# A change to a kernel

A Trainium2 kernel in raw Bass. Each change is traced through the code before it is run; then its result is given, and at the end why.

## The inputs

The reference program's inputs, by name, type and shape:

~~~text
L0_attn_hidden_states: float32 [4, 512, 512]
L0_attn_q_weight: float32 [512, 512]
L0_attn_q_scale: float32 [512]
L0_attn_k_weight: float32 [128, 512]
L0_attn_k_scale: float32 [128]
L0_attn_v_weight: float32 [128, 512]
L0_attn_v_scale: float32 [128]
L0_attn_o_weight: float32 [512, 512]
L0_attn_o_scale: float32 [512]
L0_ffn_w1: float32 [1792, 512]
L0_ffn_mean_w1: float32 [1792, 512]
L0_ffn_w2: float32 [512, 1792]
L0_ffn_mean_w2: float32 [512, 1792]
L0_ffn_w3: float32 [1792, 512]
L0_ffn_mean_w3: float32 [1792, 512]
~~~

## The kernel

This version passes the check below. Parts that the changes do not touch are left out, as marked.

~~~python
import numpy as np
import concourse.bass as bass
from concourse import mybir
from contextlib import ExitStack
FP32 = mybir.dt.float32
FP32R = mybir.dt.float32r
BF16 = mybir.dt.bfloat16
I32 = mybir.dt.int32
I8 = mybir.dt.int8
ALU = mybir.AluOpType
ACT = mybir.ActivationFunctionType
AX = mybir.AxisListType
P = 128
BATCH, SEQ, HID = 4, 512, 512
HEADS, KV_HEADS = 32, 8
HEAD_DIM = HID // HEADS
REP = HEADS // KV_HEADS
GROUPS = BATCH * KV_HEADS
INTER = 1792
KT = HID // P
TT = SEQ // P
NT = BATCH * TT
IT = INTER // P
QT, KTILE, VTILE, OT = 0, 4, 5, 6
WTILES = 10
BIT_IN = 768
EPS = 1e-5
# ... lines 28 to 35 stand in the diff
def settle(eng):
    eng.nop(nofuse=True)
Y_RING = 4
RING = 4
class Chain:
    def __init__(self, eng, sem):
        self.eng, self.sem, self.base, self.k, self.saved = eng, sem, 0, 0, 0
    def link(self, ins):
        ins.then_inc(self.sem, 1)
        self.k += 1
        self.eng.wait_ge(self.sem, self.base + self.k)
    def enter(self, i, per):
        self.saved, self.per = self.base + self.k, per
        self.base, self.k = self.saved + i * per, 0
    def leave(self, times):
        assert self.k == self.per, (self.k, self.per)
        self.base, self.k = self.saved + times * self.per, 0
def decoder_layer(nc, x, q_w, q_s, k_w, k_s, v_w, v_s, o_w, o_s, w1, m1, w2, m2, w3, m3, out):
    ctx = ExitStack()
    def sem(name):
        return ctx.enter_context(nc.semaphore(name))
    def sems(name, n):
        return [sem(f"{name}{i}") for i in range(n)]
# ... lines 59 to 65 stand in the diff
    x1_dram = nc.dram_tensor("residual", [NT, P, HID], FP32, kind="Internal").ap()
    keep = region(ctx)
    ident = keep("ident", [P, P])
    ident16 = keep("ident16", [P, P], BF16)
    half = keep("minus_half", [P, NT])
    ones = keep("ones", [P, P])
    signs_o = keep("signs_o", [P, KT, HID], FP32R)
    fac_row = keep("fac_row", [P, 2, KT, P])
    dsum = keep("dsum", [P, 3, IT])
    dtot = keep("dtot", [P, 3])
# ... lines 76 to 80 left out
    v_sb = mid("v_sb", [P, GROUPS, TT, HEAD_DIM])
    with ExitStack() as scope:
        sb = region(scope)
        x_sb = sb("x_sb", [P, NT, HID])
        w_sgn = sb("w_sgn", [P, WTILES, HID], BF16)
        w_nat = sb("w_nat", [P, WTILES, HID])
        signs = sb("signs_qkv", [P, KT, BIT_IN], FP32R)
        scl = sb("scl", [P, WTILES])
        wstat = sb("wstat", [P, 6, WTILES])
        stats = sb("stats", [P, NT, 6])
        mv = sb("mv", [P, NT, 2])
        ve = sb("ve", [P, NT])
        rstd = sb("rstd", [P, NT])
        xn = [sb(f"xn{p}", [P, TT, HID]) for p in range(2)]
        xh = [sb(f"xh{p}", [P, KT, SEQ], FP32R) for p in range(2)]
        xl = [sb(f"xl{p}", [P, KT, SEQ], FP32R) for p in range(2)]
        yq = [w_nat[:, n, :] for n in range(Y_RING)]
        q_hi = sb("q_hi", [P, 5, SEQ], FP32R)
        q_lo = sb("q_lo", [P, 5, SEQ], FP32R)
        g_mask = [sb(f"g_mask{p}", [P, SEQ], I32) for p in range(2)]
# ... lines 101 to 108 stand in the diff
        probs = [sb(f"probs{s}", [P, REP, SEQ]) for s in range(TT)]
        u_sb = [sb(f"u_sb{s}", [P, SEQ]) for s in range(2)]
    until_c.close()
    late = region(ctx)
    wh = [late(f"wh{p}", [P, 2, HID], FP32R) for p in range(2)]
    wl = [late(f"wl{p}", [P, 2, HID], FP32R) for p in range(2)]
    dh = [late(f"dh{p}", [P, HID], FP32R) for p in range(2)]
    dl = [late(f"dl{p}", [P, HID], FP32R) for p in range(2)]
    w1T = late("w1T", [P, IT, HID])
    w3T = late("w3T", [P, IT, HID])
    w2T = late("w2T", [P, IT, HID])
    fxh = late("fxh", [P, KT, SEQ], FP32R)
    fxl = late("fxl", [P, KT, SEQ], FP32R)
    an = late("an", [P, TT, HID])
    ah = late("ah", [P, KT, SEQ], FP32R)
    al = late("al", [P, KT, SEQ], FP32R)
    x1 = late("x1", [P, TT, HID])
    oy = late("oy", [P, SEQ])
    o_mask = late("o_mask", [P, SEQ], I32)
    o_alt = late("o_alt", [P, SEQ])
# ... lines 129 to 133 left out
    with ExitStack() as scope:
        sb = region(scope)
        sgn = sb("sgn", [P, IT, 3, HID], I8)
    with ExitStack() as scope:
        sb = region(scope)
        gate = sb("gate", [P, SEQ])
        hh = [sb(f"hh{p}", [P, SEQ], FP32R) for p in range(2)]
        hl = [sb(f"hl{p}", [P, SEQ], FP32R) for p in range(2)]
        res = sb("res", [P, TT, HID])
    psum = ctx.enter_context(nc.psum_tensor("psum", [P, 8, 512], FP32))
    BANK = [psum[:, i, :] for i in range(8)]
    x_in = sems("x_in", BATCH)
# ... lines 146 to 159 left out
    xh_ok = sems("xh_ok", 2)
    xl_ok = sems("xl_ok", 2)
    q_mm = sem("q_mm")
    yq_ok = sem("yq_ok")
    mask_ok = sem("mask_ok")
    yg_ok = sem("yg_ok")
    qh_ok = sem("qh_ok")
    ql_ok = sem("ql_ok")
    part_out = sems("part_out", 5)
    vT_mm = sem("vT_mm")
# ... lines 170 to 176 stand in the diff
    s_max = sem("s_max")
    mT_ok = sem("mT_ok")
    sh_hi = sem("sh_hi")
    sh_lo = sem("sh_lo")
    shift_in = sems("shift_in", 4)
    t_mm = sem("t_mm")
    exp_ok = sem("exp_ok")
    pv_mm = sem("pv_mm")
    u_ok = sem("u_ok")
    u_out = sems("u_out", 2)
# ... lines 187 to 230 left out
    WEIGHT_SETS = ((QT, 4), (KTILE, 2), (OT, 4))
    LAST_G = GROUPS - 1
# ... lines 233 to 237 left out
    S_AHEAD = 14
    S_USES = GROUPS * 8
    SUMS_STEP = (0, 3)
    ATTENDED_STEP = (2, 0)
    SPLIT_STEP = (2, 1)
    MEANS_STEP = (2, 1)
    PROJECT_STEPS = [(2, 2), (2, 3), (3, 0), (3, 1)]
    NORM_TILES = (1, 2)
    MEAN_BANK = 0
    def att_bank(b, n):
        return n if isinstance(b, int) else 6 + n % 2
# ... lines 249 to 270 stand in the diff
        sp.wait_ge(fac_out, 16)
        sp.dma_start(fac_row[:].rearrange("p a t c -> p a (t c)"),
                     fac_dram[:, OT:].rearrange("a w p -> a (w p)").unsqueeze(0).to_broadcast([P, 2, KT * P])
                     ).then_inc(fac_in, 16)
        with sp.Fori(0, 2) as i:
            for p in range(2):
                b = 2 * i + p
# ... lines 278 to 283 stand in the diff
                                dst = q_dram[bass.ds(g, 1), part].rearrange("o d j t -> (o j) d t")
# ... lines 285 to 307 stand in the diff
                sp.dma_start(dst[:, k, :], sources[k][bass.ds(e * P, P), :]).then_inc(done, 16)
            sp.dma_start(dst[:, 2, :].rearrange("p (t c) -> p t c", c=P),
                         sources[2][:, bass.ds(e * P, P)].rearrange("(t p) c -> p t c", p=P)).then_inc(done, 16)
        def load_sums(b):
            settle(sp)
            for k in range(KT):
                sp.dma_start(sums[2 * REP * TT * k:2 * REP * TT * (k + 1)],
                             u_dram[bass.ds(b, 1), k, :, HEAD_DIM, :].rearrange("o r (q t) -> (o r) q t", q=TT)
                             ).then_inc(sums_in, 16)
        def load_batch(b):
            sp.dma_start(x1[:], x[bass.ds(b, 1)].rearrange("o (t p) c -> (o p) t c", p=P)).then_inc(x_again, 16)
            for kt in range(KT):
                sp.dma_start(an[:, kt, :], u_dram[bass.ds(b, 1), kt].rearrange("o r c t -> (o r) c t")[:, 0:HEAD_DIM, :]
                             ).then_inc(an_in, 16)
        def load_reciprocals(b):
            sp.wait_ge(rec_ok, b + 1)
            settle(sp)
            sp.dma_start(rec_dram[bass.ds(b, 1)].rearrange("o h (q t) -> (o h q) t", q=TT), sums[:]).then_inc(rec_out, 16)
            sp.wait_ge(rec_out, 16 * (b + 1))
            settle(sp)
            for kt in range(KT):
                heads = rec_dram[bass.ds(b, 1), 2 * REP * kt:2 * REP * (kt + 1), :].rearrange("o h t -> (o h) t")
                sp.dma_start(al[:, kt, :].bitcast(FP32), heads.unsqueeze(1).to_broadcast([2 * REP, HEAD_DIM, SEQ])
                             ).then_inc(an_in, 16)
        def sp_steps(i, first=False, last=False):
            for s in range(4):
                g = 4 * i + s
                if s % 2 == 0 and not last:
                    h = s // 2
                    if not first:
                        sp.wait_ge(fsum_ok, 3 * (2 * i + h - 1))
                        sp.wait_ge(fsgn_ok, 3 * (2 * i + h - 1))
                        settle(sp)
                    load_tile(2 * i + h, wn[h], (w1, w3, w2), fw_in[h])
                    load_tile(2 * i + h, mn[h], (m1, m3, m2), fw_in[h])
                if not (last and s > 0):
                    positive(sp, t_mm, 16 * g)
                    load_group(sp, g + 3, (s + 3) % 4, slot_in[(s + 3) % 4])
# ... lines 346 to 350 left out
                    load_sums(0)
                    load_batch(0)
                if last and s == 1:
                    load_reciprocals(0)
                if last and s >= 2:
                    if s == 2:
                        sp.wait_ge(fsum_ok, 3 * IT)
                        sp.wait_ge(fsgn_ok, 3 * IT)
                    for e in range(2 * (s - 2), 2 * (s - 1)):
                        load_tile(e, stage[e], (m1, m3, m2), m_in[e])
# ... lines 361 to 367 stand in the diff
        def store_residual(b):
            sp.wait_ge(x1_ok, 4 * (b + 1))
            settle(sp)
            sp.dma_start(x1_dram[bass.ds(4 * b, 4)].rearrange("t p c -> p t c"), x1[:]).then_inc(x1_out, 16)
        for e in range(RING, IT):
            sp.wait_ge(wT_mm, 3 * (e - RING + 1))
            load_tile(e, stage[e % RING], (m1, m3, m2), m_in[e % RING])
        store_residual(0)
        for p in range(2):
            sp.wait_ge(u_out[p], 16 * GROUPS // 2)
        def finish_batch(b):
            settle(sp)
            sp.wait_ge(x1_out, 16 * (b + 1))
            settle(sp)
            sp.dma_start(res[:], x1_dram[bass.ds(4 * b, TT)].rearrange("t p c -> p t c")).then_inc(res_in, 16)
            for t in range(TT):
                sp.wait_ge(res_ok, CREDIT + 4 * b + t + 1)
                settle(sp)
                sp.dma_start(out[bass.ds(b, 1), t * P:(t + 1) * P, :].rearrange("o p c -> (o p) c"),
                             res[:, t, :]).then_inc(out_done, 16)
        sp.wait_ge(wT_mm, 3 * IT)
        with sp.Fori(0, BATCH - 1) as b:
            load_sums(b + 1)
            sp.wait_ge(x2T_mm, 4 * (b + 1))
            settle(sp)
            sp.wait_ge(x1_out, 16 * (b + 1))
            settle(sp)
            sp.wait_ge(xn2_ok, 4 * (b + 1))
            settle(sp)
            sp.wait_ge(o_mm, 4 * (b + 1))
            settle(sp)
# ... lines 399 to 403 left out
            settle(sp)
        finish_batch(BATCH - 1)
        sp.wait_ge(out_done, 64 * BATCH)
    @block.gpsimd
    def _(pool):
        nc.gpsimd.memset(ident[:], 0.0).then_inc(const_ok, 1)
        pool.wait_ge(const_ok, 1)
        nc.gpsimd.affine_select(out=ident[:], in_=ident[:], compare_op=ALU.not_equal, fill=1.0, base=0,
                                pattern=[[-1, P]], channel_multiplier=1).then_inc(const_ok, 1)
        pool.wait_ge(const_ok, 2)
        nc.gpsimd.tensor_copy(ident16[:], ident[:]).then_inc(const_ok, 1)
        nc.gpsimd.memset(half[:], -0.5).then_inc(const_ok, 1)
        nc.gpsimd.memset(ones[:], 1.0).then_inc(const_ok, 1)
        pool.wait_ge(const_ok, 5)
        pool.wait_ge(stat_ch, 2 * NT + 1)
        nc.gpsimd.tensor_tensor(rstd[:], ve[:], half[:], ALU.pow).then_inc(rstd_ok, 1)
# ... lines 420 to 449 stand in the diff
        def pool_steps(i, first=False, last=False):
            for s in range(4):
                g = 4 * i + s
                if s % 2 == 1 and not last:
                    h = s // 2
                    pool.wait_ge(vs_ok, g + 1)
                    settle(pool)
# ... lines 457 to 474 stand in the diff
            pool.wait_ge(ve2_ok, b + 1)
            nc.gpsimd.tensor_tensor(rstd2[:], ve2[:], half[:, 0:TT], ALU.pow).then_inc(rstd2_ok, 1)
        norm_factor(0)
        def split_down(b, e, src, parity):
            n = IT * b + e
            pool.wait_ge(d_mm, CREDIT + n - 1)
            settle(pool)
            nc.gpsimd.tensor_copy(dh[parity][:], w2T[:, bass.ds(src, 1), :].rearrange("p o c -> p (o c)")
                                  ).then_inc(dh_ok, 1)
        pool.wait_ge(wT_ok, 3 * IT)
        with pool.Fori(0, BATCH - 1) as b:
# ... lines 486 to 490 left out
        with pool.Fori(0, IT // 2) as i:
            for p in range(2):
                split_down(BATCH - 1, 2 * i + p, 2 * i + p, p)
    @block.scalar
    def _(act):
        act.nop(nofuse=True).then_inc(silu_ok, CREDIT)
        act.nop(nofuse=True).then_inc(yq_ok, CREDIT)
        def load_weight(src, t0, tiles, done):
            act.dma_start(w_nat[:, t0:t0 + tiles, :], src.rearrange("(t p) c -> p t c", p=P)).then_inc(done, 16)
# ... lines 500 to 503 left out
        for src, t0, tiles in ((q_s, QT, 4), (k_s, KTILE, 1), (v_s, VTILE, 1), (o_s, OT, 4)):
            act.dma_start(scl[:, t0:t0 + tiles], src.rearrange("(t p) -> p t", p=P),
                          allow_slow_non_contiguous=True).then_inc(scl_in, 16)
        for n, (t0, tiles) in enumerate(WEIGHT_SETS):
            act.wait_ge(wstat_ok, n + 1)
            for m in range(t0, t0 + tiles):
                nc.scalar.activation(w_sgn[:, m, :], w_nat[:, m, :], ACT.Sign,
                                     scale=wstat[:, 2, m:m + 1]).then_inc(sgn_ok, 1)
            for m in range(t0, t0 + tiles):
                act.wait_ge(sgnT_ok, m + 1)
                dst = signs[:, :, m * P:(m + 1) * P] if m < OT else signs_o[:, :, (m - OT) * P:(m - OT + 1) * P]
                src = BANK[m % 4].bitcast(BF16)[:, 0:HID].rearrange("p (t c) -> p t c", c=P)
                nc.scalar.activation(dst, src, ACT.Copy).then_inc(signs_ok, 1)
        act.wait_ge(wstat_ok, 5)
        def scale_tile(b, m, slot):
            n = MT * b + m
            act.wait_ge(q_mm, n + 1)
            act.wait_ge(yg_ok, CREDIT + n + 1 - Y_RING)
# ... lines 522 to 528 stand in the diff
            nc.scalar.activation(v_sb[:, bass.ds(KV_HEADS * b, KV_HEADS), :, :],
                                 BANK[7].rearrange("p (t h d) -> p h t d", t=TT, d=HEAD_DIM), ACT.Copy).then_inc(v_ok, 1)
        with act.Fori(0, 2) as i:
            for p in range(2):
                for kt in range(KT):
                    act.wait_ge(xT_ok[p], CREDIT + 4 * i + kt + 1)
                    nc.scalar.activation(xh[p][:, kt, :], BANK[kt], ACT.Copy).then_inc(xh_ok[p], 1)
            for p in range(2):
                b = 2 * i + p
                for m in range(MT):
# ... lines 539 to 544 left out
        act.wait_ge(v_ok, BATCH)
        def hi_attended(b, kt):
            act.wait_ge(aT_ok, 4 * b + kt + 1)
            positive(act, o_mm, 4 * b)
            nc.scalar.activation(ah[:, kt, :], an[:, kt, :], ACT.Copy).then_inc(ah_ok, 1)
        def hi_norm(b, kt):
            act.wait_ge(x2T_mm, 4 * b + kt + 1)
            positive(act, u_mm, IT * b)
            nc.scalar.activation(fxh[:, kt, :], BANK[norm_bank(b, kt)], ACT.Copy).then_inc(fxh_ok, 1)
        def act_steps(i, first=False, last=False):
            base = 4 * i
# ... lines 556 to 568 stand in the diff
                        for k in range(KT):
                            hi_attended(0, k)
                    if s % 2 == 1 and kt > 0 and not last:
                        e = 2 * i + s // 2
                        act.wait_ge(fd_ok, e + 1)
                        nc.scalar.activation(sgn[:, bass.ds(e, 1), kt - 1, :].rearrange("p o c -> p (o c)"),
                                             wn[s // 2][:, kt - 1, :], ACT.Sign).then_inc(fsgn_ok, 1)
        def copy_u(g, s, reused):
            act.wait_ge(pv_mm, 4 * g + 4)
            if reused is not None:
# ... lines 579 to 585 stand in the diff
        def weights_out(e):
            for k, dst in enumerate((w1T, w3T, w2T)):
                act.wait_ge(wT_mm, 3 * e + k + 1)
                nc.scalar.activation(dst[:, e, :], BANK[3 * (e % 2) + k], ACT.Copy).then_inc(wT_ok, 1)
        for p in range(2):
            act.wait_ge(u_out[p], 16 * GROUPS // 2)
        for e in range(IT - 1):
            weights_out(e)
            if e + 1 in NORM_TILES:
                n = 2 * NORM_TILES.index(e + 1)
# ... lines 596 to 598 left out
        def hi_gate_up(n, src, parity):
            if n is not None:
                act.wait_ge(u_mm, n - 1)
            for k, w in enumerate((w1T, w3T)):
                nc.scalar.activation(wh[parity][:, k, :], w[:, bass.ds(src, 1), :].rearrange("p o c -> p (o c)"),
                                     ACT.Copy).then_inc(wh_ok, 1)
        def act_tile(b, e, nxt, p):
# ... lines 606 to 608 left out
            nc.scalar.activation(gate[:], BANK[GATE], ACT.Silu).then_inc(silu_ok, 1)
# ... lines 610 to 617 left out
        with act.Fori(0, BATCH - 1) as b:
# ... lines 619 to 624 left out
        with act.Fori(0, IT // 2 - 1) as i:
            for p in range(2):
                act_tile(BATCH - 1, 2 * i + p, 2 * i + p + 2, p)
        for e in range(IT - 2, IT):
            act_tile(BATCH - 1, e, None, e % 2)
    @block.vector
    def _(dve):
        dve.nop(nofuse=True).then_inc(h_ok, CREDIT)
        dve.nop(nofuse=True).then_inc(yg_ok, CREDIT)
        dve.nop(nofuse=True).then_inc(ql_ok, CREDIT)
        dve.nop(nofuse=True).then_inc(xl_ok[0], CREDIT)
        dve.nop(nofuse=True).then_inc(xl_ok[1], CREDIT)
        dve.nop(nofuse=True).then_inc(hl_ok, CREDIT)
        dve.nop(nofuse=True).then_inc(res_ok, CREDIT)
# ... lines 639 to 644 left out
        def weight_scales(n):
            t0, tiles = WEIGHT_SETS[n]
            c = slice(t0, t0 + tiles)
            dve.wait_ge(w_in[n], (16, 32, 16)[n])
            chain.link(v.tensor_reduce(wstat[:, 0, c], w_nat[:, c, :], AX.X, ALU.add, apply_absolute_value=True))
# ... lines 650 to 670 left out
        def norm(i, p):
            for t in range(TT):
                tile = 4 * (2 * i + p) + t
                dve.wait_ge(xT_ok[p], CREDIT + 4 * i)
                v.tensor_scalar(xn[p][:, t, :], x_sb[:, bass.ds(tile, 1), :].rearrange("p o c -> p (o c)"),
                                mv[:, bass.ds(tile, 1), 0:1].rearrange("p o c -> p (o c)"),
                                rstd[:, bass.ds(tile, 1)], ALU.subtract, ALU.mult).then_inc(xn_ok[p], 1)
        def guard(b, m, slot):
# ... lines 679 to 689 left out
            settle(dve)
# ... lines 691 to 693 left out
            v.tensor_tensor(q_lo[:, m, :], g_alt[m % 2][:], q_hi[:, m, :].bitcast(FP32), ALU.subtract).then_inc(ql_ok, 1)
        with dve.Fori(0, 2) as i:
            for p in range(2):
                norm(i, p)
            for p in range(2):
                for kt in range(KT):
                    dve.wait_ge(xh_ok[p], 4 * i + kt + 1)
                    v.tensor_tensor(xl[p][:, kt, :], BANK[kt], xh[p][:, kt, :].bitcast(FP32),
                                    ALU.subtract).then_inc(xl_ok[p], 1)
            for p in range(2):
# ... lines 704 to 719 stand in the diff
                                   ALU.max, ALU.subtract).then_inc(sh_lo, 1)
        def invert_sums(b):
            dve.wait_ge(sums_in, 64 * (b + 1))
            v.reciprocal(sums[:], sums[:]).then_inc(rec_ok, 1)
        def attended(b, kt):
            if kt == 0:
                dve.wait_ge(an_in, 128 * (b + 1))
            v.tensor_tensor(an[:, kt, :], an[:, kt, :], al[:, kt, :].bitcast(FP32), ALU.mult).then_inc(aT_ok, 1)
        def lo_attended(b, kt):
            dve.wait_ge(ah_ok, 4 * b + kt + 1)
            v.tensor_tensor(al[:, kt, :], an[:, kt, :], ah[:, kt, :].bitcast(FP32), ALU.subtract).then_inc(al_ok, 1)
        def lo_norm(b, kt):
            dve.wait_ge(fxh_ok, 4 * b + kt + 1)
            v.tensor_tensor(fxl[:, kt, :], BANK[norm_bank(b, kt)], fxh[:, kt, :].bitcast(FP32), ALU.subtract
                            ).then_inc(fxl_ok, 1)
        def residual(b, t, chain):
# ... lines 736 to 738 left out
            v.tensor_tensor(y, BANK[att_bank(b, t)], row[0], ALU.mult).then_inc(oy_ok, 1)
# ... lines 740 to 744 left out
            settle(dve)
# ... lines 746 to 751 left out
        def second_norm(b, chain):
            settle(dve)
# ... lines 754 to 764 left out
        def weight_means():
            dve.wait_ge(fac_in, 16)
            dve.wait_ge(fsum_ok, 3 * IT)
            v.tensor_reduce(dtot[:], dsum[:], AX.X, ALU.add).then_inc(dtot_ok, 1)
            dve.wait_ge(ctot_mm, 1)
            v.tensor_scalar(coeff[:], BANK[MEAN_BANK][:, 0:3], 1.0 / (INTER * HID), None, ALU.mult).then_inc(coeff_ok, 1)
        def dve_steps(i, first=False, last=False):
            base = 4 * i
            for s in range(4):
                g = base + s
                for kt in range(TT):
                    for a in range(2):
                        nn = 8 * s + 2 * kt + a + S_AHEAD
                        if not (last and nn >= 32):
                            maxima(base, nn)
                        if s % 2 == 1 and kt != 2 and a == 1 and not last:
                            k = min(kt, 2)
                            dve.wait_ge(fd_ok, 2 * i + s // 2 + 1)
                            v.tensor_reduce(dsum[:, k, bass.ds(2 * i + s // 2, 1)], wn[s // 2][:, k, :], AX.X, ALU.add,
# ... lines 784 to 790 stand in the diff
                    if last and (s, kt) == MEANS_STEP:
                        weight_means()
                    if last and (s, kt) == ATTENDED_STEP:
                        for k in range(KT):
                            attended(0, k)
                    if last and (s, kt) == SPLIT_STEP:
                        for k in range(KT):
                            lo_attended(0, k)
                    if last and (s, kt) in PROJECT_STEPS:
                        residual(0, PROJECT_STEPS.index((s, kt)), c_chain)
        for nn in range(S_AHEAD):
            maxima(0, nn)
# ... lines 803 to 809 stand in the diff
        dve.wait_ge(coeff_ok, 1)
        dve.wait_ge(fsgn_ok, 3 * IT)
        for e in range(IT):
            slot = e % RING
            dve.wait_ge(m_in[slot], 48 * (e // RING + 1))
            for k in range(3):
                v.scalar_tensor_tensor(stage[slot][:, k, :], sgn[:, e, k, :], coeff[:, k:k + 1], stage[slot][:, k, :],
                                       ALU.mult, ALU.add).then_inc(w_ok, 1)
            if e in NORM_TILES:
                n = 2 * NORM_TILES.index(e)
                lo_norm(0, n)
                lo_norm(0, n + 1)
        def lo_gate_up(done, src, parity):
            for k, w in enumerate((w1T, w3T)):
                dve.wait_ge(wh_ok, done + k + 1)
                v.tensor_tensor(wl[parity][:, k, :], w[:, bass.ds(src, 1), :].rearrange("p o c -> p (o c)"),
                                wh[parity][:, k, :].bitcast(FP32), ALU.subtract).then_inc(wl_ok, 1)
        def dve_tile(b, e, src, nxt, p):
# ... lines 828 to 830 left out
            v.tensor_tensor(gate[:], gate[:], BANK[UP], ALU.mult).then_inc(h_ok, 1)
# ... lines 832 to 834 left out
            v.tensor_tensor(dl[p][:], w2T[:, bass.ds(src, 1), :].rearrange("p o c -> p (o c)"),
# ... lines 836 to 838 left out
        def results(b):
            dve.wait_ge(d_mm, CREDIT + IT * (b + 1))
            dve.wait_ge(res_in, 16 * (b + 1))
            for t in range(TT):
                v.tensor_tensor(res[:, t, :], BANK[DOWN + t], res[:, t, :], ALU.add).then_inc(res_ok, 1)
        for p in range(2):
            lo_gate_up(2 * p, p, p)
        with dve.Fori(0, BATCH - 1) as b:
# ... lines 847 to 862 left out
            c_chain.leave(BATCH - 1)
        with dve.Fori(0, IT // 2 - 1) as i:
            for p in range(2):
                dve_tile(BATCH - 1, 2 * i + p, 2 * i + p, 2 * i + p + 2, p)
        for e in range(IT - 2, IT):
            dve_tile(BATCH - 1, e, e, None, e % 2)
        results(BATCH - 1)
    @block.tensor
    def _(pe):
        pe.nop(nofuse=True).then_inc(d_mm, CREDIT)
        pe.nop(nofuse=True).then_inc(vT_mm, CREDIT)
        pe.nop(nofuse=True).then_inc(xT_ok[0], CREDIT)
        pe.nop(nofuse=True).then_inc(xT_ok[1], CREDIT)
        mm, tr = nc.tensor.matmul, nc.tensor.transpose
        pe.wait_ge(const_ok, 5)
        for m in range(WTILES):
            pe.wait_ge(sgn_ok, m + 1)
            positive(pe, signs_ok, m - 3)
            for kt in range(KT):
                last = tr(BANK[m % 4].bitcast(BF16)[:, kt * P:(kt + 1) * P], w_sgn[:, m, kt * P:(kt + 1) * P], ident16[:])
            last.then_inc(sgnT_ok, 1)
        pe.wait_ge(signs_ok, WTILES)
        def transpose_values_in(b):
            pe.wait_ge(yg_ok, CREDIT + MT * (b + 1))
            for t in range(TT):
                last = tr(BANK[7][:, t * P:(t + 1) * P], g_alt[1][:, t * P:(t + 1) * P], ident[:])
            last.then_inc(vT_mm, 1)
        with pe.Fori(0, 2) as i:
            for p in range(2):
                pe.wait_ge(xn_ok[p], 4 * (i + 1))
                for kt in range(KT):
                    pe.wait_ge(xl_ok[1 - p], CREDIT + 4 * (i + p - 1) + kt + 1)
                    for t in range(TT):
                        last = tr(BANK[kt][:, t * P:(t + 1) * P], xn[p][:, t, kt * P:(kt + 1) * P], ident[:])
                    last.then_inc(xT_ok[p], 1)
            for p in range(2):
                b = 2 * i + p
                pe.wait_ge(xl_ok[p], CREDIT + 4 * (i + 1))
                for m in range(MT):
                    pe.wait_ge(yq_ok, CREDIT + MT * b + m - 2)
                    w = slice(m * P, (m + 1) * P)
                    for kt in range(KT):
                        mm(BANK[4 + m % 3], signs[:, kt, w], xh[p][:, kt, :], start=(kt == 0), stop=False)
                        last = mm(BANK[4 + m % 3], signs[:, kt, w], xl[p][:, kt, :], start=False, stop=(kt == KT - 1))
                    last.then_inc(q_mm, 1)
                    if p == 1 and m == 1:
                        transpose_values_in(b - 1)
# ... lines 910 to 942 stand in the diff
            if kt == 0:
                pe.wait_ge(vs_ok, g + 1)
                positive(pe, u_ok, g)
            for j in range(REP):
                last = mm(psum[32 * j:32 * j + 32, 6, :], v_slot[s % 2][:, kt, :], probs[kt][:, j, :],
                          start=(kt == 0), stop=(kt == TT - 1))
            last.then_inc(pv_mm, 1)
        def project(b, t):
            if t == 0:
                pe.wait_ge(al_ok, 4 * (b + 1))
                positive(pe, fxl_ok, 4 * b)
            if t >= 2 and not isinstance(b, int):
                pe.wait_ge(oy_ok, 4 * b + t - 1)
            for kt in range(KT):
                mm(BANK[att_bank(b, t)], ah[:, kt, t * P:(t + 1) * P], signs_o[:, kt, :], start=(kt == 0), stop=False)
                last = mm(BANK[att_bank(b, t)], al[:, kt, t * P:(t + 1) * P], signs_o[:, kt, :],
                          start=False, stop=(kt == KT - 1))
            last.then_inc(o_mm, 1)
        def transpose_norm(b, kt):
# ... lines 962 to 964 left out
            if kt >= 2:
                if isinstance(b, int):
                    pe.wait_ge(fxl_ok, kt - 1)
                else:
                    pe.wait_ge((silu_ok, h_ok)[kt - 2], CREDIT + IT * b)
            for t in range(TT):
                last = tr(BANK[norm_bank(b, kt)][:, t * P:(t + 1) * P], an[:, t, kt * P:(kt + 1) * P], ident[:])
            last.then_inc(x2T_mm, 1)
        def pe_steps(i, first=False, last=False):
            for s in range(4):
# ... lines 975 to 998 stand in the diff
                        mm(BANK[MEAN_BANK][:, 0:3], ones[:], dtot[:], start=True, stop=True).then_inc(ctot_mm, 1)
                        pe.wait_ge(coeff_ok, 1)
                    if last and (s, kt) in PROJECT_STEPS:
                        project(0, PROJECT_STEPS.index((s, kt)))
        for nn in range(S_AHEAD):
            scores(0, nn)
# ... lines 1005 to 1011 stand in the diff
        pe.wait_ge(u_ok, GROUPS)
        for e in range(IT):
            for k in range(3):
                pe.wait_ge(w_ok, 3 * e + k + 1)
                if e == 1 and k == 0:
                    pe.wait_ge(oy_ok, TT)
                if e >= 2:
                    pe.wait_ge(wT_ok, 3 * (e - 2) + k + 1)
                for t in range(TT):
                    last = tr(BANK[3 * (e % 2) + k][:, t * P:(t + 1) * P], stage[e % RING][:, k, t * P:(t + 1) * P], ident[:])
                last.then_inc(wT_mm, 1)
            if e + 1 in NORM_TILES:
                n = 2 * NORM_TILES.index(e + 1)
# ... lines 1025 to 1027 left out
        def three(o, lhs_hi, lhs_lo, rhs_hi, rhs_lo, first, final):
            mm(o, lhs_hi, rhs_hi, start=first, stop=False)
            mm(o, lhs_hi, rhs_lo, start=False, stop=False)
            return mm(o, lhs_lo, rhs_hi, start=False, stop=final)
        def gate_up(n, p, start=None):
            for k, (bank, used, done) in enumerate(((GATE, silu_ok, g_mm), (UP, h_ok, u_mm))):
                pe.wait_ge(wl_ok, 2 * n + k + 1)
                pe.wait_ge(used, CREDIT + n)
                for kt in range(KT):
                    c = slice(kt * P, (kt + 1) * P)
                    last = three(BANK[bank], wh[p][:, k, c], wl[p][:, k, c], fxh[:, kt, :], fxl[:, kt, :],
                                 kt == 0, kt == KT - 1)
                last.then_inc(done, 1)
        def down(n, p, first, final):
            pe.wait_ge(dl_ok, n + 1)
            pe.wait_ge(hl_ok, CREDIT + n + 1)
            for t in range(TT):
                c = slice(t * P, (t + 1) * P)
                last = three(BANK[DOWN + t], hh[p][:, c], hl[p][:, c], dh[p][:], dl[p][:], first, final)
            last.then_inc(d_mm, 1)
        with pe.Fori(0, BATCH - 1) as b:
# ... lines 1049 to 1060 left out
        n = IT * (BATCH - 1)
        pe.wait_ge(fxl_ok, 4 * BATCH)
        gate_up(n, 0)
        gate_up(n + 1, 1)
        pe.wait_ge(res_ok, CREDIT + 4 * (BATCH - 1))
        down(n, 0, True, False)
        with pe.Fori(1, IT // 2) as i:
# ... lines 1068 to 1070 left out
        down(IT * BATCH - 1, 1, False, True)
# ... lines 1072 to 1075 left out
_OUTS = [((BATCH, SEQ, HID), "float32")]
def kernel(**inputs):
# ... lines 1078 to 1083 left out
    for name in _INS:
        a = _np.ascontiguousarray(inputs[name])
        arrays[f"in_{name}_dram"] = a
        args.append(nc.dram_tensor(f"in_{name}_dram", a.shape, _mybir.dt.from_np(a.dtype), kind="ExternalInput").ap())
    for i, (shape, dtype) in enumerate(_OUTS):
        dt = _mybir.dt.from_np(_np.dtype(dtype))
        args.append(nc.dram_tensor(f"out_{i}_dram", shape, dt, kind="ExternalOutput").ap())
# ... lines 1091 to 1093 left out
~~~

## The check

Each version is built for the chip and then run in the instruction-level simulator with its race detector on. The run must end, and the outputs must be finite and agree with the reference within bounds. A version can fail by a data race, a semaphore race, a deadlock, NaN or inf, wrong values, a read of memory that it has not written, or a refusal by the build. The simulator fills memory that was never written with NaN and refuses most reads of bytes that still belong to an earlier tile.

## Change 1, to the kernel above

~~~diff
--- before.py
+++ after.py
@@ -28,8 +28,11 @@
 FLT_MAX = float(np.finfo(np.float32).max)
 GUARD = 1e6
 SHIFT_MAX = 3e38
-STACK = 96
-SHIFT_ROW = 64
+ROWS = 3 * HEAD_DIM
+SHIFTED = ROWS + 2
+HALF = 64
+J_ORDER = (0, 2, 1, 3)
+RING3 = (4, 5, 7)
 def positive(eng, sem, value):
     if not isinstance(value, int) or value > 0:
         eng.wait_ge(sem, value)
@@ -59,7 +62,7 @@
     def region(scope):
         return lambda name, shape, dt=FP32: scope.enter_context(nc.sbuf_tensor(name, shape, dt))
     q_dram = nc.dram_tensor("q_parts", [GROUPS, 2, HEAD_DIM, REP, SEQ], FP32, kind="Internal").ap()
-    k_dram = nc.dram_tensor("k_stack", [GROUPS, 4 * HEAD_DIM, SEQ], FP32, kind="Internal").ap()
+    k_dram = nc.dram_tensor("k_stack", [GROUPS, ROWS, SEQ], FP32, kind="Internal").ap()
     fac_dram = nc.dram_tensor("factors", [2, WTILES, P], FP32, kind="Internal").ap()
     u_dram = nc.dram_tensor("weighted_values", [BATCH, KT, 2 * REP, 2 * HEAD_DIM, SEQ], FP32, kind="Internal").ap()
     rec_dram = nc.dram_tensor("reciprocals", [BATCH, HEADS, SEQ], FP32, kind="Internal").ap()
@@ -101,8 +104,9 @@
         g_alt = [sb(f"g_alt{p}", [P, SEQ]) for p in range(2)]
     with ExitStack() as scope:
         sb = region(scope)
-        q_slot = [sb(f"q_slot{s}", [STACK, REP, SEQ], FP32R) for s in range(4)]
-        k_slot = [sb(f"k_slot{s}", [STACK, SEQ], FP32R) for s in range(4)]
+        q_slot = [sb(f"q_slot{s}", [P, 2, SEQ], FP32R) for s in range(4)]
+        sb("below_k", [P, 4, 2, SEQ])
+        k_slot = [sb(f"k_slot{s}", [P, SEQ], FP32R) for s in range(4)]
         v_slot = [sb(f"v_slot{s}", [P, TT, 32]) for s in range(2)]
         nmx = [sb(f"nmx{s}", [P, REP * TT]) for s in range(2)]
         shift = [sb(f"shift{s}", [REP * TT, 2, P], FP32R) for s in range(2)]
@@ -170,7 +174,6 @@
     v_ok = sem("v_ok")
     first_in = sems("first_in", 3)
     slot_in = sems("slot_in", 4)
-    cleared = sem("cleared")
     slot_init = sem("slot_init")
     vs_ok = sem("vs_ok")
     s_mm = sem("s_mm")
@@ -249,22 +252,44 @@
     def norm_bank(b, n):
         return (6, 7, 6, 7)[n] if isinstance(b, int) else (6, 7, GATE, UP)[n]
     block = ctx.enter_context(nc.Block())
+    SLOT_LOADS = 8 * 16
+    PART_STORES = (64, 64, 64, 64, 48)
     def load_group(eng, g, s, done):
-        for copy in range(2):
-            eng.dma_start(q_slot[s][32 * copy:32 * copy + 32].bitcast(FP32),
-                         q_dram[bass.ds(g, 1)].rearrange("o l d j t -> (o l d) j t")
-                         ).then_inc(done, 16)
-        eng.dma_start(k_slot[s][0:SHIFT_ROW].bitcast(FP32),
-                     k_dram[bass.ds(g, 1)].rearrange("o r t -> (o r) t")).then_inc(done, 16)
+        for h in range(2):
+            rows = q_slot[s][HALF * h:HALF * h + ROWS].bitcast(FP32)
+            parts = q_dram[g, :, :, 2 * h:2 * h + 2, :]
+            for copy in range(2):
+                eng.dma_start(rows[HEAD_DIM * copy:HEAD_DIM * (copy + 1)], parts[0]).then_inc(done, 16)
+            eng.dma_start(rows[2 * HEAD_DIM:ROWS], parts[1]).then_inc(done, 16)
+            eng.dma_start(k_slot[s][HALF * h:HALF * h + ROWS].bitcast(FP32), k_dram[g]).then_inc(done, 16)
+    ring_users = [("max", 0)]
+    for g in range(GROUPS):
+        for kt in range(TT):
+            ring_users += [("score", g, kt, j) for j in J_ORDER[:3]]
+            if kt == 1 and g < LAST_G:
+                ring_users.append(("max", g + 1))
+            ring_users.append(("score", g, kt, J_ORDER[3]))
+    ring_place = {user: n for n, user in enumerate(ring_users)}
+    def ring_bank(user):
+        return RING3[ring_place[user] % len(RING3)]
+    def score_number(g, kt, j):
+        return 16 * g + 4 * kt + J_ORDER.index(j)
+    def ring_free(eng, user):
+        n = ring_place[user] - len(RING3)
+        if n < 0:
+            return
+        before = ring_users[n]
+        if before[0] == "max":
+            eng.wait_ge(sh_lo, before[1] + 1)
+        else:
+            eng.wait_ge(exp_ok, score_number(*before[1:]) + 1)
     @block.sync
     def _(sp):
         for b in range(BATCH):
             sp.dma_start(x_sb[:, b * TT:(b + 1) * TT, :],
                          x[b].rearrange("(t p) c -> p t c", p=P)).then_inc(x_in[b], 16)
         for m in range(5):
-            sp.nop(nofuse=True).then_inc(part_out[m], 64)
-        for s in range(3):
-            sp.nop(nofuse=True).then_inc(slot_in[s], 48)
+            sp.nop(nofuse=True).then_inc(part_out[m], PART_STORES[m])
         sp.wait_ge(wstat_ok, 5)
         sp.dma_start(fac_dram.rearrange("a w p -> p a w"), wstat[:, 3:5, :],
                      allow_slow_non_contiguous=True).then_inc(fac_out, 16)
@@ -278,6 +303,7 @@
                 for m in range(5):
                     for part, (src, ready) in enumerate(((q_hi, qh_ok), (q_lo, ql_ok))):
                         sp.wait_ge(ready, (0, CREDIT)[part] + 5 * b + m + 1)
+                        settle(sp)
                         if m < 4:
                             for half_tile in range(2):
                                 g = 8 * b + 2 * m + half_tile
@@ -285,23 +311,24 @@
                                 rows = src[64 * half_tile:64 * half_tile + 64, m, :].bitcast(FP32)
                                 sp.dma_start(dst, rows).then_inc(part_out[m], 16)
                         else:
-                            for copy in range(2):
-                                r = (2 * part + copy) * HEAD_DIM
+                            for r in ((HEAD_DIM, 2 * HEAD_DIM), (0,))[part]:
                                 dst = k_dram[bass.ds(8 * b, 8), r:r + HEAD_DIM, :]
                                 sp.dma_start(dst, src[:, m, :].bitcast(FP32)).then_inc(part_out[m], 16)
         def load_shift(g, s):
             for part, ready in enumerate((sh_hi, sh_lo)):
                 sp.wait_ge(ready, g + 1)
-                sp.dma_start(q_slot[s][SHIFT_ROW + part:SHIFT_ROW + part + 1].bitcast(FP32).rearrange("o j (t c) -> o (j t) c", c=P),
-                             shift[s % 2][:, part, :].bitcast(FP32)).then_inc(shift_in[s], 16)
+                for h in range(2):
+                    r = HALF * h + ROWS + part
+                    sp.dma_start(q_slot[s][r:r + 1].bitcast(FP32).rearrange("o j (t c) -> o (j t) c", c=P),
+                                 shift[s % 2][8 * h:8 * h + 8, part, :].bitcast(FP32)).then_inc(shift_in[s], 16)
         def store_values(g, s):
             sp.wait_ge(u_ok, g + 1)
             sp.dma_start(u_dram.rearrange("b k r c t -> (b k r c) t")[bass.ds(P * g, P)], u_sb[s % 2][:]
                          ).then_inc(u_out[s % 2], 16)
         sp.wait_ge(v_ok, BATCH)
         for m in range(5):
-            sp.wait_ge(part_out[m], (BATCH + 1) * 64)
-        sp.wait_ge(slot_init, 14)
+            sp.wait_ge(part_out[m], (BATCH + 1) * PART_STORES[m])
+        sp.wait_ge(slot_init, 10)
         load_shift(0, 0)
         def load_tile(e, dst, sources, done):
             for k in range(2):
@@ -361,7 +388,7 @@
                 if not (first and s == 0):
                     store_values(g - 1, s + 3)
         sp_steps(0, first=True)
-        with sp.Fori(1, GROUPS // 4 - 1) as i:
+        for i in range(1, GROUPS // 4 - 1):
             sp_steps(i)
         sp_steps(GROUPS // 4 - 1, last=True)
         store_values(LAST_G, 3)
@@ -420,30 +447,22 @@
         pool.wait_ge(sgnT_ok, WTILES)
         pool.wait_ge(rstd_ok, 1)
         for s in range(4):
-            nc.gpsimd.memset(k_slot[s][SHIFT_ROW:STACK].bitcast(FP32), 0.0).then_inc(slot_init, 1)
-        pool.wait_ge(slot_init, 4)
+            for h in range(2):
+                nc.gpsimd.memset(k_slot[s][HALF * h + 32:HALF * h + HALF].bitcast(FP32), 1.0).then_inc(slot_init, 1)
+        pool.wait_ge(slot_init, 8)
         for s in range(2):
             nc.gpsimd.memset(v_slot[s][:, :, HEAD_DIM:], 1.0).then_inc(slot_init, 1)
-        pool.wait_ge(slot_init, 6)
-        for s in range(4):
-            nc.gpsimd.memset(k_slot[s][SHIFT_ROW:SHIFT_ROW + 2].bitcast(FP32), 1.0).then_inc(slot_init, 1)
         pool.wait_ge(slot_init, 10)
         for p in range(2):
             pool.wait_ge(xn_ok[p], 8)
-        for s in range(4):
-            nc.gpsimd.memset(q_slot[s][SHIFT_ROW:STACK].bitcast(FP32), 0.0).then_inc(slot_init, 1)
         for m in range(5):
-            pool.wait_ge(part_out[m], 2 * 64)
+            pool.wait_ge(part_out[m], 2 * PART_STORES[m])
         for g in range(3):
             load_group(nc.gpsimd, g, g, first_in[g])
-        def clear_shift(g, s):
-            settle(pool)
-            nc.gpsimd.memset(q_slot[s][SHIFT_ROW:SHIFT_ROW + 2].bitcast(FP32), 0.0).then_inc(cleared, 1)
         def fill_values(g, s):
             settle(pool)
             nc.gpsimd.tensor_copy(v_slot[s][:, :, 0:HEAD_DIM],
                                   v_sb[:, bass.ds(g, 1), :, :].rearrange("p o t d -> p (o t) d")).then_inc(vs_ok, 1)
-        pool.wait_ge(slot_init, 14)
         pool.wait_ge(v_ok, BATCH)
         fill_values(0, 0)
         fill_values(1, 1)
@@ -457,18 +476,12 @@
                     pool.wait_ge(fw_in[h], 96 * (i + 1))
                     nc.gpsimd.tensor_tensor(wn[h][:], wn[h][:], mn[h][:], ALU.subtract).then_inc(fd_ok, 1)
                     pool.wait_ge(fd_ok, 2 * i + h + 1)
-                if not (first and s == 0):
-                    if not (last and s > 0):
-                        pool.wait_ge(t_mm, 16 * g)
-                        pool.wait_ge(vs_ok, g + 1)
-                        clear_shift(g + 3, (s + 3) % 4)
-                    if not (last and s == 3):
-                        pool.wait_ge(pv_mm, 4 * g)
-                        if not (last and s > 0):
-                            pool.wait_ge(cleared, g)
-                        fill_values(g + 1, (s + 1) % 2)
+                if not (first and s == 0) and not (last and s == 3):
+                    pool.wait_ge(pv_mm, 4 * g)
+                    pool.wait_ge(vs_ok, g + 1)
+                    fill_values(g + 1, (s + 1) % 2)
         pool_steps(0, first=True)
-        with pool.Fori(1, GROUPS // 4 - 1) as i:
+        for i in range(1, GROUPS // 4 - 1):
             pool_steps(i)
         pool_steps(GROUPS // 4 - 1, last=True)
         def norm_factor(b):
@@ -522,7 +535,7 @@
             nc.scalar.activation(yq[slot], BANK[4 + m % 3], ACT.Copy, scale=wstat[:, 3, m:m + 1]).then_inc(yq_ok, 1)
         def hi_tile(b, m):
             act.wait_ge(yg_ok, CREDIT + MT * b + m + 1)
-            act.wait_ge(part_out[m], 64 * (b + 1))
+            act.wait_ge(part_out[m], PART_STORES[m] * (b + 1))
             nc.scalar.activation(q_hi[:, m, :], g_alt[m % 2][:], ACT.Copy).then_inc(qh_ok, 1)
         def values_out(b):
             act.wait_ge(vT_mm, CREDIT + b + 1)
@@ -556,13 +569,13 @@
             for s in range(4):
                 g = base + s
                 for kt in range(TT):
-                    for j in range(REP):
-                        act.wait_ge(t_mm, 16 * g + 4 * kt + j + 1)
+                    for j in J_ORDER:
+                        act.wait_ge(t_mm, score_number(g, kt, j) + 1)
                         if j == 0:
                             positive(act, pv_mm, 4 * g + kt - 3)
-                        nc.scalar.activation(probs[kt][:, j, :], BANK[4 + j % 2], ACT.Exp,
+                        nc.scalar.activation(probs[kt][:, j, :], BANK[ring_bank(("score", g, kt, j))], ACT.Exp,
                                              scale=HEAD_DIM ** -0.5).then_inc(exp_ok, 1)
-                        if kt == 0 and j == REP - 1 and not (first and s == 0):
+                        if kt == 0 and j == J_ORDER[3] and not (first and s == 0):
                             reused = None if first and s < 3 else 4 * 2 * base + 16 * ((s - 3) // 2 + 1)
                             copy_u(g - 1, s - 1, reused)
                     if last and (s, kt) == SPLIT_STEP:
@@ -579,7 +592,7 @@
                 act.wait_ge(u_out[s % 2], reused)
             nc.scalar.activation(u_sb[s % 2][:], BANK[6], ACT.Copy).then_inc(u_ok, 1)
         act_steps(0, first=True)
-        with act.Fori(1, GROUPS // 4 - 1) as i:
+        for i in range(1, GROUPS // 4 - 1):
             act_steps(i)
         act_steps(GROUPS // 4 - 1, last=True)
         copy_u(LAST_G, 3, 16 * (GROUPS // 2 - 1))
@@ -704,16 +717,16 @@
                 for m in range(MT):
                     guard(2 * i + p, m, (MT * p + m) % Y_RING)
         def maxima(base, nn):
-            rel, j, half_tile = nn // 8, nn % 8 // 2, nn % 2
-            c = j * TT + 2 * half_tile
+            rel, q, jj = nn // 8, nn % 8 // 2, nn % 2
             dve.wait_ge(s_mm, 8 * base + nn + 1)
-            pair = psum[:, 2 * half_tile:2 * half_tile + 2, :]
-            v.tensor_reduce(nmx[rel % 2][:, c:c + 2], pair, AX.X, ALU.max, negate=True).then_inc(s_max, 1)
+            pair = psum[:, 2 * jj:2 * jj + 2, :]
+            column = nmx[rel % 2][:].rearrange("p (h j t) -> p h j t", h=2, j=2)[:, :, jj, q]
+            v.tensor_reduce(column, pair, AX.X, ALU.max, negate=True).then_inc(s_max, 1)
         def split_shift(g, s, reused):
             dve.wait_ge(mT_ok, g + 1)
             if reused is not None:
                 dve.wait_ge(shift_in[(s + 2) % 4], reused)
-            src = BANK[7][0:REP * TT, 0:P]
+            src = BANK[ring_bank(("max", g))][0:REP * TT, 0:P]
             v.tensor_scalar(shift[s % 2][:, 0, :], src, -SHIFT_MAX, SHIFT_MAX, ALU.max, ALU.min).then_inc(sh_hi, 1)
             dve.wait_ge(sh_hi, g + 1)
             v.scalar_tensor_tensor(shift[s % 2][:, 1, :], src, -SHIFT_MAX, shift[s % 2][:, 0, :].bitcast(FP32),
@@ -784,7 +797,7 @@
                                             apply_absolute_value=True).then_inc(fsum_ok, 1)
                         if kt == 1 and a == 1 and not (last and s == 3):
                             n = s + 1
-                            reused = None if first and s == 0 else 32 * i + (32 if n >= 2 else 0)
+                            reused = None if first and s == 0 else 64 * i + (64 if n >= 2 else 0)
                             split_shift(g + 1, n % 4, reused)
                     if last and (s, kt) == SUMS_STEP:
                         invert_sums(0)
@@ -803,7 +816,7 @@
             if nn == 8:
                 split_shift(0, 0, None)
         dve_steps(0, first=True)
-        with dve.Fori(1, GROUPS // 4 - 1) as i:
+        for i in range(1, GROUPS // 4 - 1):
             dve_steps(i)
         dve_steps(GROUPS // 4 - 1, last=True)
         second_norm(0, c_chain)
@@ -910,33 +923,32 @@
             pe.wait_ge(v_ok, 2 * i + 1)
             transpose_values_in(2 * i + 1)
         pe.wait_ge(v_ok, BATCH)
-        pe.wait_ge(slot_init, 14)
-        def scores(i, nn, tiles=(0, 1)):
-            rel, j, half_tile = nn // 8, nn % 8 // 2, nn % 2
+        pe.wait_ge(slot_init, 10)
+        def scores(i, nn):
+            rel, q, jj = nn // 8, nn % 8 // 2, nn % 2
             s = rel % 4
-            if nn % 8 == 0 and tiles[0] == 0:
-                if isinstance(i, int) and 4 * i + rel < 3:
-                    pe.wait_ge(first_in[s], 48)
+            if nn % 8 == 0:
+                if 4 * i + rel < 3:
+                    pe.wait_ge(first_in[s], SLOT_LOADS)
                 else:
-                    pe.wait_ge(slot_in[s], 48 * (i + rel // 4 + 1))
-                positive(pe, cleared, 4 * i + rel - 3)
-            if tiles[0] == 0:
-                positive(pe, s_max, 32 * i + nn - 1)
-            for a in tiles:
-                q = 2 * half_tile + a
-                last = mm(BANK[q], q_slot[s][:, j, q * P:(q + 1) * P], k_slot[s][:], start=True, stop=True)
-            if tiles[-1] == 1:
-                last.then_inc(s_mm, 1)
+                    pe.wait_ge(slot_in[s], SLOT_LOADS * (i + rel // 4 + (s == 3)))
+            positive(pe, s_max, 32 * i + nn - 1)
+            for h in (1, 0):
+                rows = slice(HALF * h, HALF * h + ROWS)
+                last = mm(BANK[2 * jj + h], q_slot[s][rows, jj, q * P:(q + 1) * P], k_slot[s][rows, :], start=True, stop=True)
+            last.then_inc(s_mm, 1)
         def transpose_maxima(g, s):
             pe.wait_ge(s_max, 8 * g + 8)
-            positive(pe, sh_lo, g)
-            tr(BANK[7][0:REP * TT, 0:P], nmx[s % 2][:], ident[:]).then_inc(mT_ok, 1)
+            ring_free(pe, ("max", g))
+            tr(BANK[ring_bank(("max", g))][0:REP * TT, 0:P], nmx[s % 2][:], ident[:]).then_inc(mT_ok, 1)
         def shifted_scores(i, s, kt, j):
             g = 4 * i + s
             if kt == 0 and j == 0:
-                pe.wait_ge(shift_in[s], 32 * (i + 1))
-            positive(pe, exp_ok, 16 * g + 4 * kt + j - 1)
-            mm(BANK[4 + j % 2], k_slot[s][:, kt * P:(kt + 1) * P], q_slot[s][:, j, :],
+                pe.wait_ge(shift_in[s], 64 * (i + 1))
+            ring_free(pe, ("score", g, kt, j))
+            h, jj = divmod(j, 2)
+            rows = slice(HALF * h, HALF * h + SHIFTED)
+            mm(BANK[ring_bank(("score", g, kt, j))], k_slot[s][rows, kt * P:(kt + 1) * P], q_slot[s][rows, jj, :],
                start=True, stop=True).then_inc(t_mm, 1)
         def weigh_values(g, s, kt):
             pe.wait_ge(exp_ok, 16 * g + 4 * kt + 4)
@@ -975,24 +987,19 @@
                 g = 4 * i + s
                 for kt in range(TT):
                     nn = 8 * s + 2 * kt + S_AHEAD
-                    further = not (last and nn >= 32)
-                    shifted_scores(i, s, kt, 0)
-                    if further:
-                        scores(i, nn, (0,))
-                    shifted_scores(i, s, kt, 1)
-                    if further:
-                        scores(i, nn, (1,))
-                        scores(i, nn + 1, (0,))
-                    shifted_scores(i, s, kt, 2)
-                    if further:
-                        scores(i, nn + 1, (1,))
-                    shifted_scores(i, s, kt, 3)
+                    shifted_scores(i, s, kt, J_ORDER[0])
+                    if not (last and nn >= 32):
+                        scores(i, nn)
+                        scores(i, nn + 1)
+                    shifted_scores(i, s, kt, J_ORDER[1])
+                    shifted_scores(i, s, kt, J_ORDER[2])
                     if kt > 0:
                         weigh_values(g, s, kt - 1)
                     elif not (first and s == 0):
                         weigh_values(g - 1, s + 3, TT - 1)
                     if kt == 1 and not (last and s == 3):
                         transpose_maxima(g + 1, s + 1)
+                    shifted_scores(i, s, kt, J_ORDER[3])
                     if last and (s, kt) == MEANS_STEP:
                         pe.wait_ge(dtot_ok, 1)
                         pe.wait_ge(s_max, S_USES)
@@ -1005,7 +1012,7 @@
             if nn == 8:
                 transpose_maxima(0, 0)
         pe_steps(0, first=True)
-        with pe.Fori(1, GROUPS // 4 - 1) as i:
+        for i in range(1, GROUPS // 4 - 1):
             pe_steps(i)
         pe_steps(GROUPS // 4 - 1, last=True)
         weigh_values(LAST_G, 3, TT - 1)
~~~

### Trace

1. Hunks in order.
   - Constants: `ROWS`=48, `SHIFTED`=50, `HALF`=64, `J_ORDER`, `RING3`.
   - `k_dram` shrinks to 48 rows.
   - `q_slot` becomes [128,2,512], with a 16 KiB pad; `k_slot` becomes 128 partitions.
   - `cleared` is removed.
   - `load_group` issues 8 DMAs; ring helpers are added for banks 4, 5, 7; the `slot_in` priming goes.
   - K stores go from 4 to 3 per batch; `load_shift` goes to 4 DMAs.
   - Pool: memsets of ones, no clears.
   - ACT, DVE and PE: new head order, new `nmx` columns, `shift_in` counts of 64, row-tiled matmuls.
   - Five `Fori(1, 7)` loops become Python loops.

2. Split product. Q rows are hi, hi, lo. K receives hi at r=16 and r=32 and lo at r=0, giving rows lo, hi, hi. The sum is qhi·klo + qhi·khi + qlo·khi. Only lo·lo is dropped, the same form as `three`. Rows 48 and 49 of `q_slot` carry the shift, against K rows 48 and 49. The memset of `HALF*h+32:HALF*h+HALF` puts 1.0 in 32..63 and 96..127, and later loads overwrite only up to 47 and 111. First-pass matmuls read 48 rows and second-pass ones 50, so unwritten `q_slot` rows 50..63 are never read. This also removes the need for clearing.

3. Layout. Old `q_slot`s took 4×8 KiB; new ones take 4×4 KiB plus `below_k` 4×4 KiB = 32 KiB, so `k_slot` and later buffers keep their offsets. `q_slot` lies over `x_sb` (32 KiB), whose `norm` reads end at `pool.wait_ge(xn_ok[p], 8)`. `k_slot` (8 KiB) lies over `w_sgn` (10 KiB), closed by `sgnT_ok >= WTILES`. Could SP write `q_slot[3]` early, now that the Pool memset is gone? SP first waits `v_ok >= BATCH`, which depends on PE having waited `xn_ok` for every batch.

4. Store counts. m<4 stores 2 parts × 2 halves = 64; m=4 stores 2+1 = 48. Primed with `PART_STORES`, the waits `PART_STORES[m]*(b+1)`, `2*PART_STORES[m]` and `(BATCH+1)*PART_STORES[m]` agree. Part of `guard` is left out; whether it waits on `part_out` cannot be seen. The printed `hi_tile` wait precedes `qh_ok`.

5. Load counts. Per h: two hi copies, one lo, one K; times 2 is 8 DMAs, 128 = `SLOT_LOADS`. Groups 0..2 use `first_in`. Group 3: i=0, rel=3, s=3 gives 128·1. Group 4: 128·1 on slot 0, its first SP load. Group 31: slot 3, quotient 7 plus 1 = 8 loads, 1024. Refill of slot (g+3)%4 waits `t_mm >= 16g`, which completes group g-1; matmuls complete in program order, so its earlier `scores` reads are over too. The next load's increments therefore cannot meet an older wait.

6. Shift counts. Four DMAs give 64 per group; PE waits `64*(i+1)` for group 4i+s. The reuse wait in DVE: n=1 names slot 3, group 4i-1, i loads, 64i; n=2,3,4 name slots 0,1,2, i+1 loads, 64i+64. For i=0, s=0 there is no earlier user of `shift[1]`. The `load_shift` call inside the loop is left out, but its body fits these counts.

7. Head mapping. `scores` writes head 2h+jj, query tile q, to bank 2jj+h. `maxima` reads banks 2jj, 2jj+1 as h=0,1 and writes columns 8h+4jj+q, two elements. After the transpose, rows 8h..8h+7 are (jj, q), exactly what `shift[s % 2][8 * h:8 * h + 8, part, :]` sends to row 64h+48+part, viewed as 2×4 blocks of 128. `divmod(j,2)` selects the same h and jj in the second pass.

8. Ring. Order starts max0 (bank 4), then group 0 kt0 heads 0,2,1 (5,7,4), head 3 (5). PE issues in this order: J0, J1, J2, max at kt=1, J3. Waits reach three users back: head 1 of kt0 waits `sh_lo >= 1`; max1 waits `exp_ok` of kt1's head 0. `score_number` matches ACT's iteration order, so each count names the right read. `sh_lo` follows both DVE reads of the bank. Does the first use of 4, 5, 7 follow the QKV phase? The last value transpose needs all `yg_ok`, and `pe.wait_ge(v_ok, BATCH)` closes bank 7.

9. Row tiles. h=0 and h=1 matmuls may overlap. The Trainium skill's PSUM page says different row tiles may not write one bank at once. In `scores` they target 2jj and 2jj+1; the pair returns after `s_max >= 32i+nn-1`. Second-pass neighbours use different ring banks, each reused only after a reader. Starts 0 and 64 match in both operands, and the tensor-engine page allows starts 0/32/64/96. Whether FP32R at K=48 or 50 in a half-array is accepted by the builder is not stated there; nothing printed forbids it.

10. Deadlock: kt2's head 2 now waits `sh_lo >= g+2`. That needs DVE's `split_shift(g+1)` at kt=1, which needs `maxima` up to 8s+17, issued by PE between J0 and J1 of kt=1, and `mT_ok`, issued before J3. The `shift_in` reuse concerns group g-1, loaded long before. On odd s DVE also waits `fd_ok`; Pool's subtract there needs the SP weight load from the preceding even step and a `pv_mm` already issued. No edge returns to kt2.

11. Values. `weigh_values(g-1,3)` is issued in kt0 before J3; ACT copies `u` after J3's exp; `weigh_values(g,0)` waits that `u_ok` at kt=1 after J2, and ACT needs only kt0 scores to reach it. Pool fills group g+1 after `pv_mm >= 4g`; the new `vs_ok >= g+1` is 2 at g=1, met by the two first fills. The last fill is group 31. `probs[kt]` reuse waits `4g+kt-3`, tested at j=0, which is first in `J_ORDER`.

12. Last trip: `scores` stop at (2,1), nn=32; MEANS waits all 256 `s_max` after max and J3 were issued, and DVE reaches `weight_means` after `split_shift(31)`. `project` then takes banks 0..3. Bank 7 is next used by `norm_bank`, after PE waited all exps in the final `weigh_values` and `u_ok >= GROUPS`.

13. Unrolling: every helper gets integer g; `k_dram[g]` and `bass.ds` with integers are existing styles. The ring table needs integers, and all five engines are unrolled.

14. Weighing: counts, layouts and bank orders agree. The riskiest access is the overlapping half-array writes, closed by the separate banks `BANK[2 * jj + h]` and `ring_free`. Residual risk is in unprinted lines and tile legality. The forecast is that this version will pass.

Verdict before the run: it passes the check (chance of passing: 82 in 100).

### Result

The version passed the check. It also gave the right result on a Trainium2 chip.

## Why change 1 passed

A near version failed with a data race:

~~~text
RaceCondition: Serialization hazard (Pool instruction with Q7 core 0 writing SBUF partitions 32-47 then Pool instruction with Q7 core 2 writing SBUF partitions 32-47): the earlier instruction is Pool instruction #18 and engine Pool is only synchronized with Pool instructions through #11 when the current instruction issues; two Q7 cores both reading, or both writing, the same 16 SBUF partitions at the same time can corrupt data and hang the Pool engine (seen on trn2 hardware). Make the Pool engine wait for the earlier instruction's completion before it issues the current one.
Earlier instruction:
[cut]
~~~

From that version to this one:

~~~diff
--- before.py
+++ after.py
@@ -450,4 +450,5 @@
             for h in range(2):
                 nc.gpsimd.memset(k_slot[s][HALF * h + 32:HALF * h + HALF].bitcast(FP32), 1.0).then_inc(slot_init, 1)
+        pool.wait_ge(slot_init, 8)
         for s in range(2):
             nc.gpsimd.memset(v_slot[s][:, :, HEAD_DIM:], 1.0).then_inc(slot_init, 1)
~~~

The place most easily broken is the pair of Pool memset runs on either side of `pool.wait_ge(slot_init, 8)`. The eight `k_slot` memsets start at partition 32 or 96. Since Q7 cores are counted from an operand's start partition, core 0 writes 32-47 in an `h=0` memset. The `v_slot` memsets start at partition 0 over 128 partitions, so core 2 writes 32-47 there. The bytes differ, but the partitions are the same.

The near version differs only by lacking that wait. Its message names core 0, then core 2, both writing 32-47, with Pool synchronized only through #11 when #18 is the earlier instruction. Instruction #18 is thus an `h=0` `k_slot` memset; the later one, cut from the message, is likely the first `v_slot` memset. Eight memsets increment `slot_init` by 1 each, so waiting for 8 means all have completed.

Neighbours are closed too: `pool.wait_ge(rstd_ok, 1)` before, `pool.wait_ge(slot_init, 10)` after. Starts 32 and 96 share no partitions. Before the change, `pool.wait_ge(slot_init, 4)` stood between memsets starting at 64 and the `v_slot` ones.

The deciding rule, that two Q7 cores must not write the same 16 partitions at once, comes from the message. The Trainium skill's GPSIMD page supports it: consecutive Pool instructions are no barrier between cores.

The trace in hindsight. The forecast was right. The recounts hold: 128 per slot load, 64 per shift, 48 for the K stores, and the ring order 4, 5, 7.

The trace did not reach the hazard that the near version shows. Step 1 lists "memsets of ones" and step 2 checks their rows, but no step asks which Q7 cores write which partitions, or why the wait for 8 stands there. Step 14 names the half-array writes as riskiest instead.

Step 4 left `guard` open and step 6 rested on an unprinted `load_shift` call. Step 3 leans on placement partly left out, and step 9 left legality of K=48 or 50 open. The build, the simulator pass and the right result on the chip settle that legality for this kernel.

To carry over. When a change moves the start partition of a Pool memset, or the waits between Pool instructions, count the Q7 cores from each operand's start and check that a completion wait separates neighbours whose different cores touch the same 16 partitions, even when the bytes differ.
